# A change to a kernel

A Trainium2 kernel in raw Bass. Each change is traced through the code before it is run; then its result is given, and at the end why.

## The inputs

From the reference program:

~~~python
kernel_name = 'mk_lm_tower_d1_tok_ids1024_r4_c5c45f'
~~~

The reference program's inputs, by name, type and shape:

~~~text
x: int32 [64, 128]
L0_tok_token_table: float32 [12500, 128]
L0_tok_op_table: float32 [10, 128]
L0_tok_var_table: float32 [10, 128]
L0_tok_const_table: float32 [10, 128]
L0_tok_struct_table: float32 [10, 128]
L0_tok_special_table: float32 [12460, 128]
L0_attn_W_qkv: float32 [256, 768]
L0_attn_b_qkv: float32 [768]
L0_attn_W_proj: float32 [256, 256]
L0_attn_b_proj: float32 [256]
L0_ffn_sim_matrix: float32 [256, 16]
L0_ffn_gates: float32 [16]
L0_ffn_q_proj: float32 [16, 256, 128]
L0_ffn_k_proj: float32 [16, 256, 128]
L0_ffn_v_proj: float32 [16, 256, 128]
L0_ffn_o_proj: float32 [16, 128, 256]
~~~

## The kernel

This version passes the check below. Parts that the changes do not touch are left out, as marked.

~~~python
from contextlib import ExitStack
import concourse.bass as bass
from concourse import mybir
F32 = mybir.dt.float32
F32R = mybir.dt.float32r
I32 = mybir.dt.int32
U32 = mybir.dt.uint32
ALU = mybir.AluOpType
ACT = mybir.ActivationFunctionType
AX_X = mybir.AxisListType.X
P = 128
LN_EPS = 1e-5
NORM_EPS = 1e-12
DEN_EPS = 1e-6
MASKED = -1.0e30
P1_STEPS = ["ln1_stats", "ln1_moments", "ln2_stats", "ln2_moments", "roots_in", "roots", "centers", "x1_normed", "x1_turned", "x1_T", "x1_lo", "qk_product", "v_product", "qk_negative", "qk_exp", "v_copied",
            "phi", "phi_q_turned", "kv_product", "phi_q_T", "kv_masked", "attn_sums", "attn_den", "attn_z",
            "attn", "h2", "x2_normed", "x2_turned", "x2_T", "logits_product"]
GATE_STEPS = ["gate_scaled", "earlier_rows", "rank_product", "ranks", "position_index"]
P2_STEPS = ["pair_turned", "pair_hi", "pair_lo", "pair_product", "pair_copied"]
DENSE_STEPS = ["dense_stats", "dense_moments", "dense_eps", "dense_root", "dense_x2", "dense_turned", "dense_hi",
               "dense_lo"]
# ... lines 23 to 26 left out
    def __init__(self, c, j=None, turns=None):
        self.c, self.j = c, j
        self.p, self.q = c % 2, c % 4
        self.t = c if j is None else j * 4 + c
        self.half = c // 2 if j is None else j * 2 + c // 2
        self.quarter = c // 4 if j is None else j + c // 4
        self.turns, self.eighth = turns, None
        if turns is not None or j is None:
            self.eighth = c // 8 if j is None else turns + c // 8
    def shift(self, k):
        return Tile(self.c + k, self.j, self.turns)
    @property
    def exists(self):
        return self.j is not None or self.c >= 0
    def inside(self, n):
        return self.j is not None or 0 <= self.c < n
def run(eng, step, first, last, low, high, turn=4):
    for c in range(first, low):
        step(Tile(c))
    with eng.Fori(0, (high + 1 - low) // turn) as j:
        for k in range(turn):
            step(Tile(low + k, j) if turn == 4 else Tile(low + k, j * 2, j))
    for c in range(high + 1, last + 1):
        step(Tile(c))
def build(nc, x_turned, embed, W_qkv, b_qkv, W_proj, b_proj, sim_matrix, gates, q_proj, k_proj, v_proj, o_proj, out):
    T, B = x_turned.shape
    C = embed.shape[1]
    CH = C // P
    E = gates.shape[0]
    HD = q_proj.shape[2]
    Y = 3 * HD
    D = 16
    HG = P // D
    G = C // P
    KVW = P + 2
    NUMW = P + HG
    HALF_SCALE = float(HD) ** -0.25
    REGION = (B + 1) * T
    PAIR_TILES = 2 * B + E
    WEIGHTS_FROM, DUMMIES_FROM = 7, 20
    QUAD = 4
    GROUPS = [(t, QUAD) for t in range(0, B - 8, QUAD)] + [(t, 2) for t in range(B - 8, B, 2)]
    N_ROOTS = B + 3
    N_X2, N_RAW = 10, 4
    LAST_STEP = B + 3
    BIAS_LOW = 32
    OSLOT = E // 2
    POOL_SLOTS = (0, 3, 6)
    DVE_SLOTS = [s for s in range(OSLOT) if s not in POOL_SLOTS]
    N_POOLED = 2 * len(POOL_SLOTS) - 2
    assert T == P and HD == P and C == 2 * P and E == 16 and B == 4 * E and PAIR_TILES % 8 == 0
    sorted_x = nc.dram_tensor("sorted_x", [E * REGION + E * P, C], F32, kind="Internal").ap()
    sorted_y = nc.dram_tensor("sorted_y", [PAIR_TILES * P, Y], F32, kind="Internal").ap()
    h2_rows = nc.dram_tensor("h2_rows", [B, T, C], F32, kind="Internal").ap()
    with ExitStack() as ctx:
        def sb(name, shape, dt=F32):
            return ctx.enter_context(nc.sbuf_tensor(name, shape, dt))
        def sem(name):
            return ctx.enter_context(nc.semaphore(name))
        def sems(name, n):
            return [sem(f"{name}{i}") for i in range(n)]
        ident = sb("ident", [P, P])
        x1T = sb("x1T", [P, C])
        causal, earlier = x1T[:, 0:P], x1T[:, P:2 * P]
        head_mask = sb("head_mask", [P, P])
        head_of_row = sb("head_of_row", [P, HG])
        ones = sb("ones", [P, P])
        ones_r = sb("ones_r", [P, P], F32R)
        earlier_r = sb("earlier_r", [P, P], F32R)
        ident_r = sb("ident_r", [P, P], F32R)
        causal_r = sb("causal_r", [P, P], F32R)
        zeros = sb("zeros", [P, C])
        minus_half = sb("minus_half", [P, E])
        eps = sb("eps", [P, 3])
        expert_no = sb("expert_no", [P, E])
        region_start = sb("region_start", [P, E])
        tile_no = sb("tile_no", [P, 2])
        tile_row = sb("tile_row", [P, 2])
        waiter = sb("waiter", [P, 8])
        bias = sb("bias", [P, 3 * C], F32R)
        gate_bias = sb("gate_bias", [P, E])
        gate_tmp = sb("gate_tmp", [P, E])
        ids = sb("ids", [P, B], U32)
        w_attn = sb("w_attn", [P, CH, 3 * C])
        wq = [sb(f"wq_{n}", [P, E, CH, Y], F32R) for n in ("hi", "lo")]
        wo = [sb(f"wo_{n}", [P, E, C], F32R) for n in ("hi", "lo")]
# ... lines 113 to 117 left out
        h4 = sb("h4", [P, 4, C])
        h2 = [sb(f"h2_{p}", [P, C]) for p in range(2)]
        stats = sb("stats", [P, 4, 6])
        moments = sb("moments", [P, N_ROOTS, 2, 2])
        roots_in = sb("roots_in", [P, N_ROOTS, 3])
        roots = sb("roots", [P, N_ROOTS, 3])
# ... lines 124 to 130 left out
        pqT = sb("pqT", [P, G, P])
        kvm = sb("kvm", [P, G, NUMW])
        den = sb("den", [P, G, HG])
        zden = sb("zden", [P, G, HG])
        attn = sb("attn", [P, C])
        scaled = sb("scaled", [P, QUAD, E])
        top = sb("top", [P, B, 8])
# ... lines 138 to 158 left out
        before = sb("before", [P, E])
# ... lines 160 to 201 left out
        banks = [ctx.enter_context(nc.psum_tensor(f"bank{b}", [P, 512], F32)) for b in range(8)]
        ps_x1, ps_qk, ps_v, ps_pq, ps_kvb, ps_sumb, ps_x2, ps_gate = banks
        ps_kv = ps_kvb[:, 0:G * KVW].rearrange("p (g n) -> p g n", g=G)
        ps_sums = ps_sumb[:, 0:G * NUMW].rearrange("p (g n) -> p g n", g=G)
# ... lines 206 to 212 left out
        done = {s: sem(s) for s in P1_STEPS + GATE_STEPS + P2_STEPS + DENSE_STEPS + P3_STEPS}
        rows_gathered = sems("rows_gathered", 4)
        scattered = sems("scattered", N_X2)
        h2_stored = sems("h2_stored", 2)
# ... lines 217 to 230 left out
        consts_base = sem("consts_base")
        consts_ready = sem("consts_ready")
        setup_v = sem("setup_v")
        setup_own = sem("setup_own")
# ... lines 235 to 247 left out
        dense_product = sem("dense_product")
        dense_added = sem("dense_added")
        dense_stored = sem("dense_stored")
        pairs_placed = sem("pairs_placed")
        y_filled = sem("y_filled")
        pairs_gathered = sems("pairs_gathered", 2)
        h2_loaded = sems("h2_loaded", 2)
        stored = sems("stored", 2)
        o_product = sem("o_product")
        o_scaled = sem("o_scaled")
        o_pooled = sem("o_pooled")
        o_added = sem("o_added")
        N_CONSTS = 15
        def quad_done(eng, step, g):
            if g >= 0:
                eng.wait_ge(done[step], g + 1)
        def group_at(last):
            for g, (first, n) in enumerate(GROUPS):
                if first + n - 1 == last:
                    return g
            return None
        def group_of(t):
            return next(g for g, (first, n) in enumerate(GROUPS) if first <= t < first + n)
        def groups_ended(t):
            return sum(first + n - 1 <= t for first, n in GROUPS)
        def scatters_at(step):
            tiles = []
            for first, n in GROUPS:
                at = first + n + 3
                late = first + n > B - 12
                tiles += [t for t in range(first, first + n)
                          if step == at + ((t - first) * n // QUAD // 2 if late else t - first)]
            return tiles
        def rows_before(g):
            return sum(n + 1 for _, n in GROUPS[:g])
        def over_quad(t, n):
            return t[:, :].unsqueeze(1).broadcast_to([P, n, E])
        def over_experts(t, n):
            return t.unsqueeze(2).broadcast_to([P, n, E])
        def weights_at(i):
            n = i - WEIGHTS_FROM
            return [n] if 0 <= n < 3 * E else []
        def o_weight_at(i):
            return 3 * E + i.c - 8 if i.j is None and 8 <= i.c < 8 + E else None
        def scatter_done(eng, t):
            if t >= 0:
                eng.wait_ge(scattered[t % N_X2], 32 * (t // N_X2) + 32)
        def after(eng, step, tile):
            if tile.exists:
                eng.wait_ge(done[step] if isinstance(step, str) else step, tile.t + 1)
        def landed_half(eng, by_parity, tile, dmas=1):
            if tile.exists:
                eng.wait_ge(by_parity[tile.p], tile.half * (16 * dmas) + 16 * dmas)
        def landed_quarter(eng, by_four, tile, dmas=1):
            if tile.exists:
                eng.wait_ge(by_four[tile.q], tile.quarter * (16 * dmas) + 16 * dmas)
        def rows_landed(eng, t):
            eng.wait_ge(rows_gathered[t % 4], 16 * (t // 4 + 1))
        def product_done(eng, tile, s):
            if tile.exists:
                eng.wait_ge(o_product, tile.t * OSLOT + s + 1)
        def scaled_done(eng, tile, s, part=1):
            if tile.exists:
                eng.wait_ge(o_scaled, tile.t * 2 * len(POOL_SLOTS) + 2 * POOL_SLOTS.index(s) + part + 1)
        def pooled_done(eng, tile, s):
            if tile.exists:
                eng.wait_ge(o_pooled, tile.t * N_POOLED + max(2 * POOL_SLOTS.index(s), 1))
        def o_bank(tile, s):
            return ps_o[(tile.t * OSLOT + s) % len(ps_o)]
        def added_done(eng, tile, s, n=1):
            if tile.exists:
                eng.wait_ge(o_added, tile.t * (2 * len(DVE_SLOTS)) + 2 * DVE_SLOTS.index(s) + 1 + n)
        def y_landed(eng, tile):
            if tile.exists:
                eng.wait_ge(y_stored[tile.c % 8 // 2], tile.eighth * 16 + 16)
        def run1(eng, step):
            for c in range(-7, LAST_STEP + 1):
                step(Tile(c))
        def run2(eng, step):
            for c in range(-8, PAIR_TILES + 1):
                step(Tile(c))
        def run3(eng, step):
            for c in range(-4, B + 1):
                step(Tile(c))
        def fill_regions(eng, half):
            eng.wait_ge(fill_ready, 1)
            n = E // 2
            at = nc.values_load_multi_w_load_instructions(
                fill_i[0:1, half * n:(half + 1) * n], engines=(eng.engine,), min_val=0, max_val=E * REGION - P,
                skip_runtime_bounds_check_because="a region's start and at most B * T counted rows")[1]
            for row in at:
                eng.dma_start(sorted_x[bass.ds(row, P), :], zeros[:, :]).then_inc(regions_filled, 16)
        def every_tile(eng, step):
            step(0, True)
            with eng.Fori(1, B) as t:
                step(t, False)
        def branch(eng, sorted_way, dense_way):
            eng.wait_ge(tables_ready, 1)
            flag = eng.value_load(flag_i[0:1, 0:1], min_val=0, max_val=1)
            with eng.If(flag < 1):
                sorted_way()
            with eng.Else():
                dense_way()
        def quarter_of(split_weights, n):
            if n >= 3 * E:
                return split_weights[1][:, n - 3 * E, :]
            e, part = n // 3, n % 3
            return split_weights[0][:, e, :, part * HD:(part + 1) * HD]
        def like(n):
            buf = raw[n % N_RAW]
            return buf if n >= 3 * E else buf.rearrange("p (c n) -> p c n", c=CH)
        def load_weight(sp, n):
            if n >= N_RAW:
                sp.wait_ge(weights_lo, n - N_RAW + 1)
            if n >= 3 * E:
                src = o_proj[n - 3 * E]
            else:
                src = (q_proj, k_proj, v_proj)[n % 3][n // 3].rearrange("(c p) h -> p c h", p=P)
            sp.dma_start(like(n), src).then_inc(raw_loaded[n % N_RAW], 16)
        def weight_hi(act, n):
            act.wait_ge(raw_loaded[n % N_RAW], 16 * (n // N_RAW) + 16)
            act.copy(quarter_of((wq[0], wo[0]), n), like(n)).then_inc(weights_hi, 1)
        def weight_lo(dve, n):
            dve.wait_ge(weights_hi, n + 1)
            dve.tensor_tensor(quarter_of((wq[1], wo[1]), n), like(n), quarter_of((wq[0], wo[0]), n).bitcast(F32),
                              ALU.subtract).then_inc(weights_lo, 1)
        block = ctx.enter_context(nc.Block())
        @block.sync
        def _(sp):
            sp.dma_start(ids[:, :], x_turned).then_inc(ids_loaded, 16)
            sp.wait_ge(bias_cleared, 1)
            for n in (0, BIAS_LOW):
                sp.dma_start(bias_raw[n:n + 1, :], b_qkv.unsqueeze(0)).then_inc(inputs_loaded, 16)
            sp.dma_start(gate_tmp[:, :], gates.partition_broadcast(P)).then_inc(inputs_loaded, 16)
            sp.dma_start(sim[:, :, :], sim_matrix.rearrange("(c p) e -> p c e", p=P)).then_inc(inputs_loaded, 16)
            def step1(i):
                if 0 <= i.c - DUMMIES_FROM < E:
                    n = i.c - DUMMIES_FROM
                    if n == 0:
                        sp.wait_ge(consts_ready, N_CONSTS)
                    sp.dma_start(sorted_x[E * REGION + n * P:E * REGION + (n + 1) * P, :], zeros[:, :]
                                 ).then_inc(dummies_zeroed, 16)
                for n in weights_at(i.c):
                    load_weight(sp, n)
                tile = i.shift(2)
                if tile.inside(B):
                    after(sp, "h2", tile)
                    sp.dma_start(h2_rows[tile.t], h2[tile.p][:, :]).then_inc(h2_stored[tile.p], 16)
            run1(sp, step1)
            for p in range(2):
                sp.wait_ge(h2_stored[p], 16 * (B // 2))
            fill_regions(sp, 0)
            sp.wait_ge(regions_filled, 16 * E)
# ... lines 401 to 439 left out
                def token_tile(t, first):
                    if not first:
                        sp.wait_ge(done["dense_x2"], t)
                    sp.dma_start(row_x[:, 1, :], h2_rows[t]).then_inc(dense_loaded, 16)
                    sp.wait_ge(dense_added, t * E + E)
                    sp.dma_start(sorted_y[bass.ds(t * T, T), :], row_y[:, 0, :]).then_inc(dense_stored, 16)
# ... lines 446 to 449 left out
            def step3(i):
                tile = i.shift(1)
                if tile.inside(B):
                    added_done(sp, tile.shift(-2), DVE_SLOTS[0], 0)
                    sp.dma_start(row_x[:, tile.p, :], h2_rows[tile.t]).then_inc(h2_loaded[tile.p], 16)
                tile = i.shift(-1)
                if tile.inside(B):
                    after(sp, "out_sum", tile)
                    sp.dma_start(out[tile.t], row_x[:, 2 + tile.p, :]).then_inc(stored[tile.p], 16)
# ... lines 459 to 462 left out
        def _(pool):
            def offsets(index):
                return bass.IndirectOffsetOnAxis(ap=index, axis=0)
            def gather_rows(tile):
                if tile.inside(B):
                    pool.indirect_dma_start(out=h[tile.c % 8], out_offset=None, in_=embed,
                                            in_offset=offsets(ids[:, tile.c:tile.c + 1])
                                            ).then_inc(rows_gathered[tile.q], 16)
            pool.memset(bias_raw, 0.0).then_inc(bias_cleared, 1)
            pool.memset(ident[:, :], 0.0).then_inc(ident_ready, 1)
            pool.memset(moments[:, :, :, :], 1.0).then_inc(moments_set, 1)
            pool.wait_ge(ident_ready, 1)
            pool.affine_select(out=ident[:, :], in_=ident[:, :], compare_op=ALU.not_equal, fill=1.0, base=0,
                               pattern=[[-1, P]], channel_multiplier=1).then_inc(ident_ready, 1)
            pool.memset(causal, 0.0).then_inc(consts_base, 1)
            pool.memset(head_mask[:, :], 1.0).then_inc(consts_base, 1)
            pool.memset(head_of_row[:, :], 1.0).then_inc(consts_base, 1)
            pool.memset(earlier, 1.0).then_inc(consts_base, 1)
            pool.memset(ones[:, :], 1.0).then_inc(consts_ready, 1)
            pool.memset(minus_half[:, :], -0.5).then_inc(consts_ready, 1)
            pool.wait_ge(ids_loaded, 16)
            gather_rows(Tile(0))
            pool.memset(zeros[:, :], 0.0).then_inc(consts_ready, 1)
            pool.memset(vx[:, :, :], 1.0).then_inc(consts_ready, 1)
            pool.memset(eps[:, 0:2], LN_EPS).then_inc(consts_ready, 1)
            pool.memset(eps[:, 2:3], NORM_EPS).then_inc(consts_ready, 1)
            pool.memset(before_rows[:, :, :].bitcast(F32), 0.0).then_inc(consts_ready, 1)
            pool.iota(expert_no[:, :], pattern=[[1, E]], base=0, channel_multiplier=0,
                      allow_small_or_imprecise_dtypes=True).then_inc(consts_ready, 1)
            pool.iota(tile_no[:, :], pattern=[[P, 2]], base=0, channel_multiplier=1,
                      allow_small_or_imprecise_dtypes=True).then_inc(consts_ready, 1)
            pool.iota(tile_row[:, :], pattern=[[P * P, 2]], base=0, channel_multiplier=P,
                      allow_small_or_imprecise_dtypes=True).then_inc(consts_ready, 1)
            pool.iota(region_start[:, :], pattern=[[REGION, E]], base=0, channel_multiplier=0,
                      allow_small_or_imprecise_dtypes=True).then_inc(consts_ready, 1)
            pool.wait_ge(consts_base, 4)
            pool.affine_select(out=causal, in_=causal, compare_op=ALU.is_ge, fill=MASKED, base=0,
                               pattern=[[-1, P]], channel_multiplier=1).then_inc(consts_ready, 1)
            pool.affine_select(out=earlier, in_=earlier, compare_op=ALU.is_ge, fill=0.0, base=-1,
                               pattern=[[1, P]], channel_multiplier=-1).then_inc(consts_ready, 1)
            hm = head_mask[:, :].rearrange("p (h d) -> p h d", d=D)
            pool.affine_select(out=hm, in_=hm, compare_op=ALU.is_ge, fill=0.0, base=0,
                               pattern=[[-D, HG], [0, D]], channel_multiplier=1).then_inc(consts_base, 1)
            pool.affine_select(out=head_of_row[:, :], in_=head_of_row[:, :], compare_op=ALU.is_ge, fill=0.0,
                               base=0, pattern=[[-D, HG]], channel_multiplier=1).then_inc(consts_base, 1)
            pool.wait_ge(consts_base, 6)
            pool.affine_select(out=hm, in_=hm, compare_op=ALU.is_ge, fill=0.0, base=D - 1,
                               pattern=[[D, HG], [0, D]], channel_multiplier=-1).then_inc(consts_ready, 1)
            pool.affine_select(out=head_of_row[:, :], in_=head_of_row[:, :], compare_op=ALU.is_ge, fill=0.0,
                               base=D - 1, pattern=[[D, HG]], channel_multiplier=-1).then_inc(consts_ready, 1)
            pool.wait_ge(consts_ready, N_CONSTS)
            waits_taken = [0]
            def take_wait():
                n = waits_taken[0] % 8
                waits_taken[0] += 1
                pool.tensor_tensor(waiter[:, n:n + 1], ones[:, 0:1], ones[:, 0:1], ALU.add)
            first_gathers = {-5: (1,), -4: (2,), -3: (3, 4)}
            def step1(i):
                row = i.c + 4
                if 0 <= row < N_ROOTS:
                    pool.wait_ge(done["roots_in"], row + 1)
                    pool.tensor_tensor(roots[:, row, :], roots_in[:, row, :], minus_half[:, 0:3], ALU.pow
                                       ).then_inc(done["roots"], 1)
                if i.c == -1:
                    pool.wait_ge(setup_v, 4)
                    pool.tensor_tensor(sim_inv[:, :], sim_norm[:, :], minus_half[:, :], ALU.pow
                                       ).then_inc(setup_p, 1)
                for t in first_gathers.get(i.c, (i.c + 7,) if i.c >= -2 else ()):
                    gather_rows(Tile(t))
                for t in scatters_at(i.c):
                    quad_done(pool, "position_index", group_of(t))
                    for n in range(2):
                        if n and len(scatters_at(i.c)) == 1 and i.shift(2).inside(B):
                            after(pool, "h2", i.shift(2))
                        pool.indirect_dma_start(out=sorted_x, out_offset=offsets(position_u[:, t, n:n + 1]),
                                                in_=x2[t % N_X2], in_offset=None
                                                ).then_inc(scattered[t % N_X2], 16)
            run1(pool, step1)
            def sorted_way():
# ... lines 542 to 544 left out
                for e in range(1, E):
                    if e > 2:
                        pool.wait_ge(pairs_placed, count - 1)
                    pool.tensor_scalar(term[e % 2], rows, float(e * REGION), y_step[:, e:e + 1],
                                       ALU.is_ge, ALU.mult).then_inc(pairs_placed, 1)
                    pool.wait_ge(pairs_placed, count + 1)
                    pool.tensor_tensor(total, rows if e == 1 else total, term[e % 2], ALU.add
# ... lines 552 to 557 left out
                def token_tile(t, first):
                    pool.wait_ge(done["dense_moments"], t + 1)
                    pool.tensor_tensor(roots_in[:, 0, 0:1], moments[:, 0, 0, 1:2], eps[:, 0:1], ALU.add
                                       ).then_inc(done["dense_eps"], 1)
                    pool.wait_ge(done["dense_eps"], t + 1)
                    pool.tensor_tensor(roots[:, 0, 0:1], roots_in[:, 0, 0:1], minus_half[:, 0:1], ALU.pow
                                       ).then_inc(done["dense_root"], 1)
# ... lines 565 to 606 left out
        def _(act):
            act.dma_start(w_attn[:, :, :], W_qkv.rearrange("(c p) n -> p c n", p=P)).then_inc(attn_loaded, 16)
            act.wait_ge(inputs_loaded, 64)
            act.activation(gate_bias[:, :], gate_tmp[:, :], ACT.Exp, scale=-1.0).then_inc(setup_a, 1)
            act.copy(bias[:, :], bias_raw).then_inc(setup_a, 1)
            act.wait_ge(attn_loaded, 16)
            act.copy(w_attn_s[0], w_attn[:, :, :]).then_inc(setup_a, 1)
            act.wait_ge(consts_ready, N_CONSTS)
            act.copy(earlier_r[:, :], earlier)
            act.copy(ident_r[:, :], ident[:, :])
            act.copy(causal_r[:, :], causal)
            act.copy(ones_r[:, :], ones[:, :]).then_inc(setup_a, 1)
            def step1(i):
                tile = i.shift(3)
                if tile.inside(B):
                    after(act, "qk_product", tile)
                    act.activation(qk_neg[:, :], ps_qk[:, :], ACT.Relu, scale=-1.0
                                   ).then_inc(done["qk_negative"], 1)
                    after(act, "qk_negative", tile)
                    after(act, "phi", tile.shift(-1))
                    act.activation(qk_e[:, :], qk_neg[:, :], ACT.Exp, scale=-1.0).then_inc(done["qk_exp"], 1)
                tile = i.shift(4)
                if tile.inside(B):
                    t = tile.c
                    after(act, "x1_turned", tile.shift(-1))
                    after(act, "centers", tile)
                    act.activation(x1[:, :], h[t % 8], ACT.Identity, scale=roots[:, t, 0:1],
                                   bias=centers[:, t, 0:1]).then_inc(done["x1_normed"], 1)
                tile = i.shift(1)
                if tile.inside(B):
                    t = tile.c
                    scatter_done(act, t - N_X2)
                    after(act, "centers", tile.shift(3))
                    act.activation(x2[t % N_X2], h2[tile.p][:, :], ACT.Identity, scale=roots[:, t + 3, 1:2],
                                   bias=centers[:, t + 3, 1:2]).then_inc(done["x2_normed"], 1)
                tile = i.shift(3)
                if tile.inside(B):
                    after(act, "v_product", tile)
                    after(act, "kv_product", tile.shift(-1))
                    act.copy(vx[:, :, 0:P], ps_v[:, 0:C].rearrange("p (g n) -> p g n", g=G)
                             ).then_inc(done["v_copied"], 1)
                tile = i.shift(4)
                if tile.inside(B):
                    after(act, "x1_turned", tile)
                    after(act, "v_product", tile.shift(-1))
                    act.copy(x1T_s[0], ps_x1[:, 0:C]).then_inc(done["x1_T"], 1)
                tile = i.shift(3)
                if tile.inside(B):
                    after(act, "phi_q_turned", tile)
                    after(act, "attn_sums", tile.shift(-1))
                    act.copy(pqT[:, :, :].rearrange("p g t -> p (g t)"), ps_pq[:, 0:C]
                             ).then_inc(done["phi_q_T"], 1)
                tile = i.shift(1)
                if tile.inside(B):
                    after(act, "x2_turned", tile)
                    after(act, "logits_product", tile.shift(-1))
                    act.copy(x2T[:, :], ps_x2[:, 0:C]).then_inc(done["x2_T"], 1)
                for n in weights_at(i.c):
                    weight_hi(act, n)
# ... lines 666 to 686 left out
            def dense_way():
                act.wait_ge(weights_v, 2)
                act.activation(gates_shifted, gates_shifted, ACT.Exp).then_inc(weights_a, 1)
                for e in range(E):
                    weight_hi(act, 3 * E + e)
                def token_tile(t, first):
                    act.wait_ge(done["dense_turned"], t + 1)
                    act.copy(split[0][0][:, :, :].rearrange("p c t -> p (c t)"), ps_turn[0][:, 0:C]
                             ).then_inc(done["dense_hi"], 1)
                every_tile(act, token_tile)
            branch(act, sorted_way, dense_way)
            def scale_slot(tile, s):
                k = POOL_SLOTS.index(s)
                if k == 0:
                    after(act, "o_weights", tile)
                    added_done(act, tile.shift(-1), DVE_SLOTS[0], 1)
                pooled_done(act, tile.shift(-1), s)
                product_done(act, tile, s)
                part, ps = o_part[k], o_bank(tile, s)
                for j in range(2):
                    e = 2 * s + j
                    act.mul(part[:, j, :], ps[:, j * C:(j + 1) * C], rwo[tile.p][:, e:e + 1]).then_inc(o_scaled, 1)
# ... lines 709 to 744 left out
        def _(dve):
            def attn_weights_split():
                dve.wait_ge(setup_a, 3)
                dve.tensor_tensor(w_attn_s[1], w_attn[:, :, :], w_attn_s[0].bitcast(F32), ALU.subtract
                                  ).then_inc(setup_v, 1)
            def bias_split():
                dve.wait_ge(setup_a, 2)
                last_row = slice(BIAS_LOW, BIAS_LOW + 1)
                dve.tensor_tensor(bias[last_row, :], bias_raw[last_row, :], bias[last_row, :].bitcast(F32),
                                  ALU.subtract).then_inc(setup_v, 1)
            def gates_formed():
                dve.tensor_scalar(gate_tmp[:, :], gate_bias[:, :], 1.0, None, ALU.add).then_inc(setup_own, 1)
                dve.wait_ge(setup_own, 1)
                dve.reciprocal(gate_bias[:, :], gate_tmp[:, :]).then_inc(setup_own, 1)
                dve.wait_ge(setup_t, 1)
                dve.tensor_scalar(sim_norm[:, :], ps_gate[:, 0:E], NORM_EPS, None, ALU.add).then_inc(setup_v, 1)
            def gate_columns_scaled():
                dve.wait_ge(setup_p, 1)
                dve.scalar_tensor_tensor(simn[:, :, :], sim[:, :, :], float(C) ** -0.5,
                                         sim_inv[:, :].unsqueeze(1).broadcast_to([P, CH, E]), ALU.mult, ALU.mult
                                         ).then_inc(setup_v, 1)
            def row_stats(tile, slot):
                rows_landed(dve, tile.c)
                dve.bn_stats(stats[:, 2 * slot, :], h[tile.c % 8]).then_inc(done["ln1_stats"], 1)
            dve.wait_ge(inputs_loaded, 64)
            dve.tensor_tensor(sim_sq[:, :, :], sim[:, :, :], sim[:, :, :], ALU.mult).then_inc(setup_v, 1)
            dve.wait_ge(moments_set, 1)
            gate_at = {}
            def gate_count(what):
                gate_at[what] = gate_at["all"] = gate_at.get("all", 0) + 1
                return 1
            def gate_wait(what):
                dve.wait_ge(gate_own, gate_at[what])
# ... lines 778 to 798 left out
            def experts_numbered(g):
# ... lines 800 to 808 left out
                dve.tensor_tensor(is_one[:, 0:n, :], numbers, top_at[:, tiles, 0:1].broadcast_to([P, n, E]),
                                  ALU.is_equal)
                dve.tensor_tensor(is_two[:, 0:n, :], numbers, top_at[:, tiles, 1:2].broadcast_to([P, n, E]),
                                  ALU.is_equal).then_inc(gate_own, gate_count(f"is_two {g}"))
            def rows_counted(g):
# ... lines 814 to 829 left out
            def rows_placed(g):
# ... lines 831 to 835 left out
                quad_done(dve, "ranks", g)
                dve.tensor_tensor(picked[:, 0, 0:n, :], ranks[:, 0:n, :], is_one[:, 0:n, :], ALU.mult
                                  ).then_inc(gate_own, gate_count("place_one"))
                dve.tensor_tensor(picked[:, 1, 0:n, :], ranks[:, 0:n, :], is_two[:, 0:n, :], ALU.mult
                                  ).then_inc(gate_own, gate_count("place_two"))
                gate_wait("place_one")
                dve.tensor_reduce(pair_in_x[:, tiles, 0], picked[:, 0, 0:n, :], AX_X, ALU.add)
                gate_wait("place_two")
                dve.tensor_reduce(pair_in_x[:, tiles, 1], picked[:, 1, 0:n, :], AX_X, ALU.add
                                  ).then_inc(gate_own, gate_count("position"))
                gate_wait("position")
                dve.tensor_copy(position_u[:, tiles, :], pair_in_x[:, tiles, :]).then_inc(done["position_index"], 1)
            def step1(i):
                x1_tile, attn_tile, phi_tile, ln1_tile, stats_tile = [i.shift(n) for n in (4, 2, 3, 5, 6)]
                row = i.c + 4
                if 0 <= row < N_ROOTS:
                    dve.wait_ge(done["roots"], row + 1)
                    dve.scalar_tensor_tensor(centers[:, row, :], moments[:, row, :, 0], -1.0, roots[:, row, 0:2],
                                             ALU.mult, ALU.mult).then_inc(done["centers"], 1)
                if i.c == -4:
                    bias_split()
                    dve.wait_ge(consts_ready, N_CONSTS)
                    row_stats(Tile(1), 0)
                    gates_formed()
                if i.c == 0:
                    gate_columns_scaled()
                for n in weights_at(i.c - 1):
                    weight_lo(dve, n)
                if phi_tile.inside(B):
                    after(dve, "kv_product", phi_tile.shift(-1))
                    after(dve, "qk_exp", phi_tile)
                    dve.scalar_tensor_tensor(phi[:, :], ps_qk[:, :], 0.0, qk_e[:, :], ALU.max, ALU.add
                                             ).then_inc(done["phi"], 1)
                if attn_tile.inside(B):
                    after(dve, "attn_sums", attn_tile)
                    dve.tensor_scalar(den[:, :, :], ps_sums[:, :, P:NUMW], DEN_EPS, None, ALU.add
                                      ).then_inc(done["attn_den"], 1)
                if attn_tile.inside(B):
                    after(dve, "attn_den", attn_tile)
                    dve.reciprocal(zden[:, :, :], den[:, :, :]).then_inc(done["attn_z"], 1)
                if attn_tile.inside(B):
                    after(dve, "attn_z", attn_tile)
                    dve.tensor_tensor(attn[:, :].rearrange("p (g h d) -> p g h d", g=G, d=D),
                                      ps_sums[:, :, 0:P].rearrange("p g (h d) -> p g h d", d=D),
                                      zden[:, :, :].unsqueeze(3).broadcast_to([P, G, HG, D]), ALU.mult
                                      ).then_inc(done["attn"], 1)
                if x1_tile.inside(B):
                    after(dve, "x1_T", x1_tile)
                    dve.tensor_tensor(x1T_s[1], ps_x1[:, 0:C], x1T_s[0].bitcast(F32), ALU.subtract
                                      ).then_inc(done["x1_lo"], 1)
                if ln1_tile.inside(B):
                    after(dve, "ln1_stats", ln1_tile)
                    dve.bn_aggr(moments[:, ln1_tile.c, 0, :], stats[:, 2 * i.p, :]).then_inc(done["ln1_moments"], 1)
                if attn_tile.inside(B):
                    landed_half(dve, h2_stored, attn_tile.shift(-2))
                    after(dve, "x2_normed", attn_tile.shift(-2))
                    after(dve, "attn", attn_tile)
                    dve.tensor_tensor(h2[attn_tile.p][:, :], h[attn_tile.c % 8], attn[:, :], ALU.add
                                      ).then_inc(done["h2"], 1)
                if phi_tile.inside(B):
                    after(dve, "attn_sums", phi_tile.shift(-1))
                    after(dve, "kv_product", phi_tile)
                    dve.tensor_tensor(kvm[:, :, 0:P], ps_kv[:, :, 0:P],
                                      head_mask[:, :].unsqueeze(1).broadcast_to([P, G, P]), ALU.mult)
                    dve.tensor_tensor(kvm[:, :, P:NUMW], ps_kv[:, :, P:P + 1].broadcast_to([P, G, HG]),
                                      head_of_row[:, :].unsqueeze(1).broadcast_to([P, G, HG]), ALU.mult
                                      ).then_inc(done["kv_masked"], 1)
                if attn_tile.inside(B):
                    after(dve, "h2", attn_tile)
                    dve.bn_stats(stats[:, 2 * i.p + 1, :], h2[attn_tile.p][:, :]).then_inc(done["ln2_stats"], 1)
                    after(dve, "ln2_stats", attn_tile)
                    dve.bn_aggr(moments[:, attn_tile.c + 3, 1, :], stats[:, 2 * i.p + 1, :]
                                ).then_inc(done["ln2_moments"], 1)
                row = i.c + 5
                if 0 <= row < N_ROOTS:
                    after(dve, "ln1_moments", Tile(min(row, B - 1)))
                    after(dve, "ln2_moments", attn_tile)
                    dve.tensor_scalar(roots_in[:, row, 0:2], moments[:, row, :, 1], LN_EPS, None, ALU.add)
                    dve.tensor_scalar(roots_in[:, row, 2:3], moments[:, row, 1, 1:2], LN_EPS * NORM_EPS / C, None,
                                      ALU.add).then_inc(done["roots_in"], 1)
                for back, piece in ((3, rows_placed), (2, rows_counted), (1, experts_numbered), (0, experts_chosen)):
                    g = group_at(i.c - back)
                    if g is not None:
                        piece(g)
                if i.c == -5:
# ... lines 921 to 925 left out
            def link(ins):
                chain[0] += 1
                ins.then_inc(table_v, 1)
                dve.wait_ge(table_v, chain[0])
# ... lines 930 to 936 left out
            link(dve.tensor_copy(tiles_f[:, :], tiles_i[:, :]))
            link(dve.tensor_tensor_scan(tiles_cum[:, :], ones[:, 0:E], tiles_f[:, :], 0.0, ALU.mult, ALU.add))
            def over_tiles(t):
                return t[:, :].unsqueeze(1).broadcast_to([P, 2, E])
            link(dve.tensor_tensor(full[:, 0, :, :], over_tiles(tiles_cum),
                                   tile_no[:, :].unsqueeze(2).broadcast_to([P, 2, E]), ALU.is_le))
            link(dve.tensor_tensor(full[:, 1, :, :], full[:, 0, :, :], over_tiles(tiles_f), ALU.mult))
            link(dve.tensor_reduce(n_full[:, :, :], full[:, :, :, :], AX_X, ALU.add))
            link(dve.scalar_tensor_tensor(tab_tmp[:, 0:2], n_full[:, 1, :], float(-P), tile_row[:, :],
                                          ALU.mult, ALU.add))
            dve.tensor_scalar(tab[:, :, 0], n_full[:, 0, :], float(E - 1), None, ALU.min)
            link(dve.scalar_tensor_tensor(tab[:, :, 1], n_full[:, 0, :], float(REGION), tab_tmp[:, 0:2],
# ... lines 949 to 959 left out
            def routing_part(n):
                buf = (routing[:, :, :], wide[0])[n // 2 % 2]
                numbers = expert_no[:, :].unsqueeze(1).broadcast_to([P, B, E])
                dve.wait_ge(weights_v, 8 + n)
                if n == 4:
                    dve.tensor_tensor(routing[:, :, :], routing[:, :, :], wide[0], ALU.add).then_inc(routed, 1)
                elif n % 2 == 0:
                    dve.tensor_tensor(buf, numbers, top_two_f[:, :, n // 2:n // 2 + 1].broadcast_to([P, B, E]),
                                      ALU.is_equal).then_inc(weights_v, 1)
                else:
                    dve.tensor_tensor(buf, buf, pair_w[:, :, n // 2:n // 2 + 1].broadcast_to([P, B, E]), ALU.mult
                                      ).then_inc(weights_v, 1)
            def sorted_way():
# ... lines 973 to 983 left out
                dve.wait_ge(weights_a, 1)
                dve.tensor_tensor(gap[:, :], pair_w[:, :, 1], gates_open[:, :], ALU.mult).then_inc(weights_v, 1)
                dve.wait_ge(weights_v, 6)
                dve.tensor_scalar(gates_open[:, :], gap[:, :], 1.0, None, ALU.add).then_inc(weights_v, 1)
                dve.wait_ge(weights_v, 7)
                dve.reciprocal(pair_w[:, :, 0], gates_open[:, :]).then_inc(routed_v, 1)
                dve.wait_ge(routed_v, 1)
                dve.tensor_tensor(pair_w[:, :, 1], pair_w[:, :, 0], gap[:, :], ALU.mult).then_inc(weights_v, 1)
                def step2(i):
                    tile = i.shift(2)
# ... lines 994 to 1009 left out
            def dense_way():
# ... lines 1011 to 1013 left out
                def then(ins):
                    own[0] += 1
                    ins.then_inc(routed_v, 1)
                    dve.wait_ge(routed_v, own[0])
# ... lines 1018 to 1038 left out
                def token_tile(t, first):
# ... lines 1040 to 1042 left out
                    dve.wait_ge(dense_loaded, t * 16 + 16)
                    dve.bn_stats(stats[:, 0, :], row_x[:, 1, :]).then_inc(done["dense_stats"], 1)
                    dve.wait_ge(done["dense_stats"], t + 1)
                    dve.tensor_copy(tab_tmp[:, 0:1], ones[:, 0:1])
                    dve.bn_aggr(moments[:, 0, 0, :], stats[:, 0, :]).then_inc(done["dense_moments"], 1)
                    dve.wait_ge(done["dense_root"], t + 1)
                    dve.tensor_scalar(row_x[:, 0, :], row_x[:, 1, :], moments[:, 0, 0, 0:1], roots[:, 0, 0:1],
                                      ALU.subtract, ALU.mult).then_inc(done["dense_x2"], 1)
                    dve.tensor_copy(rwo[0][:, :], now)
                    dve.wait_ge(done["dense_hi"], t + 1)
# ... lines 1053 to 1084 left out
            def step3(i):
# ... lines 1086 to 1096 left out
                if tile.inside(B):
                    after(dve, "probs", tile)
                    after(dve, "o_weights", tile.shift(-1))
                    dve.reciprocal(psumm[:, 1:2], psumm[:, 0:1]).then_inc(done["probs_rsum"], 1)
                if last.inside(B):
                    after(dve, "v_sum", last)
# ... lines 1103 to 1125 left out
                if tile.inside(B):
                    after(dve, "first_row", tile)
                    dve.scalar_tensor_tensor(qkv[tile.q][:, :], row_y[:, 2 * tile.p + 1, :],
                                             pair_w[:, bass.ds(tile.t, 1), 1:2].rearrange("p o n -> p (o n)"),
                                             qkv[tile.q][:, :], ALU.mult, ALU.add).then_inc(done["qkv_sum"], 1)
                if i.inside(B):
                    add_slot(i, DVE_SLOTS[4])
            run3(dve, step3)
        @block.tensor
        def _(pe):
            def product(ps, left, right):
                n = len(left[0])
                for c in range(n):
                    pe.matmul(ps, left[1][c], right[0][c], start=(c == 0), stop=False)
                    pe.matmul(ps, left[0][c], right[1][c], start=False, stop=False)
                    last = pe.matmul(ps, left[0][c], right[0][c], start=False, stop=(c == n - 1))
                return last
            def turn(ps, *pieces):
                for n, piece in enumerate(pieces):
                    last = pe.transpose(ps[:, n * P:(n + 1) * P], piece, ident[:, :])
                return last
            def halves(t):
                return [t[:, c * P:(c + 1) * P] for c in range(2)]
            pe.wait_ge(consts_ready, N_CONSTS)
            pe.wait_ge(setup_v, 1)
            for c in range(CH):
# ... lines 1152 to 1154 left out
            def attn_product(tile, ps, lo, hi, name):
                pe.matmul(ps[:, 0:hi - lo], ones_r[:, :], bias[:, lo:hi], start=True, stop=False)
                turned = [halves(x) for x in x1T_s]
                for c in range(CH):
                    for x, w, end in ((1, 0, False), (0, 1, False), (0, 0, c == CH - 1)):
                        last = pe.matmul(ps[:, 0:hi - lo], turned[x][c], w_attn_s[w][:, c, lo:hi], start=False,
                                         stop=end)
                last.then_inc(done[name], 1)
            def step1(i):
# ... lines 1164 to 1172 left out
                if tile.inside(B):
                    quad_done(pe, "ranks", groups_ended(i.c - 4) - 1)
                    after(pe, "attn", tile.shift(-1))
                    after(pe, "phi_q_T", tile)
                    after(pe, "kv_masked", tile)
                    for g in range(G):
                        last = pe.matmul(ps_sums[:, g, :], pqT[:, g, :], kvm[:, g, :], start=True, stop=True)
                    last.then_inc(done["attn_sums"], 1)
                if i.inside(B):
                    g = group_of(i.c)
# ... lines 1183 to 1205 left out
                    after(pe, "x2_normed", tile)
# ... lines 1207 to 1263 left out
                def token_tile(t, first):
                    if not first:
                        pe.wait_ge(dense_added, t * E)
                    pe.wait_ge(done["dense_x2"], t + 1)
                    turn(ps_turn[0], *halves(row_x[:, 0, :])).then_inc(done["dense_turned"], 1)
                    for e in range(E):
                        if e >= 4:
                            pe.wait_ge(dense_added, t * E + e - 3)
                        if e == 0:
                            pe.wait_ge(done["dense_lo"], t + 1)
                        product(ps_y[e % 4][:, 0:Y], [[w[:, c, :] for c in range(CH)] for w in split[0]],
                                [[w[:, e, c, :] for c in range(CH)] for w in wq]).then_inc(dense_product, 1)
# ... lines 1276 to 1279 left out
            def bank_before(s):
                n = s - len(ps_o)
                return n % OSLOT, 0 if n >= 0 else 1
            def o_slot(tile, s):
                user, back = bank_before(s)
                (scaled_done if user in POOL_SLOTS else added_done)(pe, tile.shift(-back), user)
                if s == 0:
                    after(pe, "aoT_lo", tile)
                two = [w[:, 2 * s:2 * s + 2, :].rearrange("p e c -> p (e c)") for w in wo]
                product(o_bank(tile, s)[:, :], [[a] for a in aoT[tile.p]], [[w] for w in two]).then_inc(o_product, 1)
            def step3(i):
                def slots(*numbers):
                    if i.inside(B):
                        for s in numbers:
                            o_slot(i, s)
# ... lines 1295 to 1320 left out
_TABLES = ["L0_tok_op_table", "L0_tok_var_table", "L0_tok_const_table", "L0_tok_struct_table",
           "L0_tok_special_table"]
_INS = ["x_turned", "embed_table", "L0_attn_W_qkv", "L0_attn_b_qkv", "L0_attn_W_proj",
        "L0_attn_b_proj", "L0_ffn_sim_matrix", "L0_ffn_gates", "L0_ffn_q_proj", "L0_ffn_k_proj",
        "L0_ffn_v_proj", "L0_ffn_o_proj"]
def kernel(**inputs):
# ... lines 1327 to 1336 left out
    for name in _INS:
        a = _np.ascontiguousarray(laid_out[name])
        arrays[f"in_{name}"] = a
        args.append(nc.dram_tensor(f"in_{name}", a.shape, _mybir.dt.from_np(a.dtype), kind="ExternalInput").ap())
    b, t = inputs["x"].shape
    c = 2 * inputs["L0_tok_token_table"].shape[1]
    args.append(nc.dram_tensor("out_h", (b, t, c), _mybir.dt.float32, kind="ExternalOutput").ap())
# ... lines 1344 to 1347 left out
~~~

## The check

Each version is built for the chip and then run in the instruction-level simulator with its race detector on. The run must end, and the outputs must be finite and agree with the reference within bounds. A version can fail by a data race, a semaphore race, a deadlock, NaN or inf, wrong values, a read of memory that it has not written, or a refusal by the build. The simulator fills memory that was never written with NaN and refuses most reads of bytes that still belong to an earlier tile.

## Change 1, to the kernel above

~~~diff
--- before.py
+++ after.py
@@ -97,7 +97,7 @@
         causal_r = sb("causal_r", [P, P], F32R)
         zeros = sb("zeros", [P, C])
         minus_half = sb("minus_half", [P, E])
-        eps = sb("eps", [P, 3])
+        eps = sb("eps", [P, 4])
         expert_no = sb("expert_no", [P, E])
         region_start = sb("region_start", [P, E])
         tile_no = sb("tile_no", [P, 2])
@@ -257,7 +257,7 @@
         o_scaled = sem("o_scaled")
         o_pooled = sem("o_pooled")
         o_added = sem("o_added")
-        N_CONSTS = 15
+        N_CONSTS = 16
         def quad_done(eng, step, g):
             if g >= 0:
                 eng.wait_ge(done[step], g + 1)
@@ -486,6 +486,7 @@
             pool.memset(vx[:, :, :], 1.0).then_inc(consts_ready, 1)
             pool.memset(eps[:, 0:2], LN_EPS).then_inc(consts_ready, 1)
             pool.memset(eps[:, 2:3], NORM_EPS).then_inc(consts_ready, 1)
+            pool.memset(eps[:, 3:4], DEN_EPS).then_inc(consts_ready, 1)
             pool.memset(before_rows[:, :, :].bitcast(F32), 0.0).then_inc(consts_ready, 1)
             pool.iota(expert_no[:, :], pattern=[[1, E]], base=0, channel_multiplier=0,
                       allow_small_or_imprecise_dtypes=True).then_inc(consts_ready, 1)
@@ -616,7 +617,14 @@
             act.copy(ident_r[:, :], ident[:, :])
             act.copy(causal_r[:, :], causal)
             act.copy(ones_r[:, :], ones[:, :]).then_inc(setup_a, 1)
+            def denominators(tile):
+                after(act, "attn_sums", tile)
+                after(act, "attn_z", tile.shift(-1))
+                act.activation(den[:, :, :], ps_sums[:, :, P:NUMW], ACT.Identity, bias=eps[:, 3:4]
+                               ).then_inc(done["attn_den"], 1)
             def step1(i):
+                if i.shift(2).inside(B):
+                    denominators(i.shift(2))
                 tile = i.shift(3)
                 if tile.inside(B):
                     after(act, "qk_product", tile)
@@ -845,6 +853,27 @@
                                   ).then_inc(gate_own, gate_count("position"))
                 gate_wait("position")
                 dve.tensor_copy(position_u[:, tiles, :], pair_in_x[:, tiles, :]).then_inc(done["position_index"], 1)
+            def attention_inverses(tile):
+                after(dve, "attn_den", tile)
+                dve.reciprocal(zden[:, :, :], den[:, :, :]).then_inc(done["attn_z"], 1)
+            def attention_formed(tile):
+                after(dve, "attn_z", tile)
+                dve.tensor_tensor(attn[:, :].rearrange("p (g h d) -> p g h d", g=G, d=D),
+                                  ps_sums[:, :, 0:P].rearrange("p g (h d) -> p g h d", d=D),
+                                  zden[:, :, :].unsqueeze(3).broadcast_to([P, G, HG, D]), ALU.mult
+                                  ).then_inc(done["attn"], 1)
+            def residual_added(tile):
+                landed_half(dve, h2_stored, tile.shift(-2))
+                after(dve, "x2_normed", tile.shift(-2))
+                after(dve, "attn", tile)
+                dve.tensor_tensor(h2[tile.p][:, :], h[tile.c % 8], attn[:, :], ALU.add).then_inc(done["h2"], 1)
+            def second_stats(tile):
+                after(dve, "h2", tile)
+                dve.bn_stats(stats[:, 2 * tile.p + 1, :], h2[tile.p][:, :]).then_inc(done["ln2_stats"], 1)
+            def second_moments(tile):
+                after(dve, "ln2_stats", tile)
+                dve.bn_aggr(moments[:, tile.c + 3, 1, :], stats[:, 2 * tile.p + 1, :]
+                            ).then_inc(done["ln2_moments"], 1)
             def step1(i):
                 x1_tile, attn_tile, phi_tile, ln1_tile, stats_tile = [i.shift(n) for n in (4, 2, 3, 5, 6)]
                 row = i.c + 4
@@ -859,26 +888,13 @@
                     gates_formed()
                 if i.c == 0:
                     gate_columns_scaled()
-                for n in weights_at(i.c - 1):
-                    weight_lo(dve, n)
                 if phi_tile.inside(B):
                     after(dve, "kv_product", phi_tile.shift(-1))
                     after(dve, "qk_exp", phi_tile)
                     dve.scalar_tensor_tensor(phi[:, :], ps_qk[:, :], 0.0, qk_e[:, :], ALU.max, ALU.add
                                              ).then_inc(done["phi"], 1)
                 if attn_tile.inside(B):
-                    after(dve, "attn_sums", attn_tile)
-                    dve.tensor_scalar(den[:, :, :], ps_sums[:, :, P:NUMW], DEN_EPS, None, ALU.add
-                                      ).then_inc(done["attn_den"], 1)
-                if attn_tile.inside(B):
-                    after(dve, "attn_den", attn_tile)
-                    dve.reciprocal(zden[:, :, :], den[:, :, :]).then_inc(done["attn_z"], 1)
-                if attn_tile.inside(B):
-                    after(dve, "attn_z", attn_tile)
-                    dve.tensor_tensor(attn[:, :].rearrange("p (g h d) -> p g h d", g=G, d=D),
-                                      ps_sums[:, :, 0:P].rearrange("p g (h d) -> p g h d", d=D),
-                                      zden[:, :, :].unsqueeze(3).broadcast_to([P, G, HG, D]), ALU.mult
-                                      ).then_inc(done["attn"], 1)
+                    attention_inverses(attn_tile)
                 if x1_tile.inside(B):
                     after(dve, "x1_T", x1_tile)
                     dve.tensor_tensor(x1T_s[1], ps_x1[:, 0:C], x1T_s[0].bitcast(F32), ALU.subtract
@@ -886,26 +902,23 @@
                 if ln1_tile.inside(B):
                     after(dve, "ln1_stats", ln1_tile)
                     dve.bn_aggr(moments[:, ln1_tile.c, 0, :], stats[:, 2 * i.p, :]).then_inc(done["ln1_moments"], 1)
-                if attn_tile.inside(B):
-                    landed_half(dve, h2_stored, attn_tile.shift(-2))
-                    after(dve, "x2_normed", attn_tile.shift(-2))
-                    after(dve, "attn", attn_tile)
-                    dve.tensor_tensor(h2[attn_tile.p][:, :], h[attn_tile.c % 8], attn[:, :], ALU.add
-                                      ).then_inc(done["h2"], 1)
                 if phi_tile.inside(B):
                     after(dve, "attn_sums", phi_tile.shift(-1))
                     after(dve, "kv_product", phi_tile)
                     dve.tensor_tensor(kvm[:, :, 0:P], ps_kv[:, :, 0:P],
                                       head_mask[:, :].unsqueeze(1).broadcast_to([P, G, P]), ALU.mult)
+                if attn_tile.inside(B):
+                    residual_added(attn_tile)
+                if phi_tile.inside(B):
                     dve.tensor_tensor(kvm[:, :, P:NUMW], ps_kv[:, :, P:P + 1].broadcast_to([P, G, HG]),
                                       head_of_row[:, :].unsqueeze(1).broadcast_to([P, G, HG]), ALU.mult
                                       ).then_inc(done["kv_masked"], 1)
                 if attn_tile.inside(B):
-                    after(dve, "h2", attn_tile)
-                    dve.bn_stats(stats[:, 2 * i.p + 1, :], h2[attn_tile.p][:, :]).then_inc(done["ln2_stats"], 1)
-                    after(dve, "ln2_stats", attn_tile)
-                    dve.bn_aggr(moments[:, attn_tile.c + 3, 1, :], stats[:, 2 * i.p + 1, :]
-                                ).then_inc(done["ln2_moments"], 1)
+                    second_stats(attn_tile)
+                for n in weights_at(i.c - 1):
+                    weight_lo(dve, n)
+                if attn_tile.inside(B):
+                    second_moments(attn_tile)
                 row = i.c + 5
                 if 0 <= row < N_ROOTS:
                     after(dve, "ln1_moments", Tile(min(row, B - 1)))
~~~

### Trace

1. Inventory, in diff order.
- `eps` grows from [P, 3] to [P, 4], 4 bytes per partition.
- `N_CONSTS` goes from 15 to 16.
- Pool gains one memset of `eps[:, 3:4]` that increments `consts_ready`.
- ACT gains `denominators`, which reads `ps_sums`, writes `den`, waits on `attn_sums` and `attn_z`, and increments `attn_den`. It is called first in ACT's `step1` for tile i+2.
- DVE gains five helpers: `attention_inverses`, `attention_formed`, `residual_added`, `second_stats`, `second_moments`.
- DVE's `step1` loses its early `weight_lo` loop, the `den` add, the in-line reciprocal, the in-line `attn` product, and the in-line h2 and stats code.
- In the last hunk, `residual_added` goes between the two `kvm` products, `second_stats` after them, then the `weight_lo` loop, then `second_moments`.

2. Does the constant count match? Increments of `consts_ready` on Pool: `ones`, `minus_half`, `zeros`, `vx`, `eps[:, 0:2]`, `eps[:, 2:3]`, the new `eps[:, 3:4]`, `before_rows` make 8. Four iotas make 12. The selects on `causal` and `earlier` make 14. The final selects on `hm` and `head_of_row` make 16. Printed waiters use the name `N_CONSTS`, so 16 is reachable and covers the new column. The waits in left-out lines are not visible.

3. Is the new ACT operand written before it is read? `bias=eps[:, 3:4]` is a [P, 1] SBUF operand, and ACT passes `act.wait_ge(consts_ready, N_CONSTS)` before any `step1`. The Trainium skill's ScalarE page gives `func(scale * in + bias)` with a per-partition pointer bias, and PSUM is readable by ScalarE. The output `den` is fp32 in SBUF. With Identity and the bias column set to `DEN_EPS`, the value is the same sum as before. Legal and ordered.

4. Is `den` safe across engines? The RAW is held by `after(dve, "attn_den", tile)` in `attention_inverses`. The WAR on the next tile is held by `after(act, "attn_z", tile.shift(-1))`, since the reciprocal that reads `den` increments `attn_z`. For tile 0 the shifted tile has c = -1, so `exists` is false and no wait is emitted. For tile 1 the wait is `attn_z >= 1`.

5. Which waits went with the removed DVE `den` block? It had `after(dve, "attn_sums", attn_tile)`. DVE now learns of `attn_sums` through `attn_den`, which ACT increments only after its own `attn_sums` wait. The ordering chain remains for anything on DVE that follows `attention_inverses`.

6. Where did the removed `attn` product go? The old code had, under `if attn_tile.inside(B)`, `after(dve, "attn_z", attn_tile)`, then the `tensor_tensor` into `attn` with `.then_inc(done["attn"], 1)`. The new body of that text is inside `def attention_formed(tile)`. A definition emits nothing, so the question is where it is called.

7. Searching the new `step1` on DVE in order, by the `+` and context lines:
- `weight_lo` is gone from the early position.
- `phi` is unchanged.
- `attention_inverses(attn_tile)` is called.
- `x1T_s[1]` is formed. One line lies between the two hunks (old 885, new 901). It is the unchanged `.then_inc(done["x1_lo"], 1)`.
- `ln1_moments` is unchanged.
- The first `kvm` product runs, then `residual_added(attn_tile)`, then the second `kvm` product.
- `second_stats(attn_tile)`, `weight_lo`, and `second_moments(attn_tile)` follow.

No call of `attention_formed` appears. The other four helpers are each called once.

8. Could a left-out line call it? The name is new in this diff, and lines outside the hunks are unchanged from a program in which the name did not exist. No unchanged line can call a helper that had no definition there. So `attention_formed` emits no instruction.

9. Could `done["attn"]` be raised elsewhere? The printed code has a single increment of it, the one now inside the uncalled helper. Its printed waiters are `residual_added` on DVE and `after(pe, "attn", tile.shift(-1))` on PE. Left-out lines are unchanged, and the baseline semantics of one increment per tile, `tile.t + 1`, leave no room for a second per-tile increment that would have kept the protocol meaningful.

10. First trips on DVE, by number. `run1` goes from c = -7.
- At c = -3, `phi_tile` is tile 0 and `attn_tile` is tile -1, which is not inside. DVE does `phi` and both `kvm` products for tile 0, and `kv_masked` becomes 1.
- At c = -2, `attn_tile` is tile 0. DVE forms `phi` for tile 1, and `attention_inverses` waits `attn_den >= 1`.
- On ACT at c = -2, `denominators` takes tile 0 and waits `attn_sums >= 1`. PE's product for tile 0 needs `phi_q_T >= 1` (ACT, c = -3) and `kv_masked >= 1` (DVE, c = -3). Its `attn` wait names tile -1 and is skipped. So these inputs are available, subject to the hidden part of PE's `step1`.
- `attn_z` becomes 1. DVE goes on to `x1_lo` of tile 2, the `ln1_moments` of tile 3, and the first `kvm` product for tile 1.
- `residual_added(Tile(0))` skips both shift(-2) waits (c = -2 does not exist) and emits `after(dve, "attn", tile)`, a wait for `attn >= 1`.

The semaphore is at 0 and nothing raises it. DVE stops there for ever.

11. What else stops? DVE never increments `h2`, so SP's `after(sp, "h2", tile)` for tile 0 never passes. `kv_masked` stays at 1, so PE's `attn_sums` for tile 1 never issues. PE would also wait `attn >= 1`. ACT at c = -1 waits `attn_sums >= 2`. Middle and last trips are not reached.

12. Does another fault come before that point? `attn` is never written, but its reader stands behind the wait that never passes, so no NaN read happens. ACT's read of the `ps_sums` bank in tile 0 follows `attn_sums >= 1`, and the DVE read of that bank is not emitted, so no two engines meet there. The moved `weight_lo` first acts at i.c = 8, past the stop. `second_stats` uses `2 * tile.p + 1`, and `tile` is i shifted by 2, so its parity equals `i.p`.

13. Weighing: the constant count, the new bias column and the `den` handshake hold. The one fault is certain on every schedule. The product that raises `done["attn"]` is defined in a helper that no line calls, while DVE waits for it in tile 0. The forecast is that the simulator stops with DVE blocked in step c = -2, a deadlock.

Verdict before the run: it deadlocks (chance of passing: 2 in 100).

### Result

The version deadlocked.

~~~text
DeadlockException: Deadlock detected!
simulate(): machine quiescent with 11 timeline(s) still parked — deadlock:
  The program has branches, so an instruction said to be still to come may never run.
  Core 0: DVE is stuck at I-8892 (TensorTensor, kernel.py:869): attn (Sem124) is 0 and must be >= 1. Nothing found on this core adds to it.
  Core 0: PE is stuck at I-15434 (EventSemaphore, just before kernel.py:1192): attn (Sem124) is 0 and must be >= 1. Nothing found on this core adds to it.
  Core 0: PL is stuck at I-2244 (TensorTensor, kernel.py:525): roots_in (Sem104) is 3 and must be >= 4. DVE I-8901 (TensorScalarPtr, kernel.py:927) would add 1, but comes 6 instructions after I-8892, where DVE is stuck; 63 more instructions would add to it.
  Core 0: SP is stuck at I-59 (DMACopy, kernel.py:395): h2 (Sem125) is 0 and must be >= 1. DVE I-8892 (TensorTensor, kernel.py:869) would add 1, but DVE is stuck at it; 63 more instructions would add to it.
  Core 0: ACT is stuck at I-4472 (EventSemaphore, just before kernel.py:623): attn_sums (Sem121) is 1 and mus
~~~

## Trying a fix

Steps 8 and 10 of the trace found this fault: DVE's I-8892 is the h2 sum in `residual_added`, held at `attn` 0 against 1. PE's `attn` wait has the same source. A repair must call `attention_formed` after `attention_inverses`, the product's former place.

~~~diff
--- before.py
+++ after.py
@@ -896,4 +896,5 @@
                 if attn_tile.inside(B):
                     attention_inverses(attn_tile)
+                    attention_formed(attn_tile)
                 if x1_tile.inside(B):
                     after(dve, "x1_T", x1_tile)
~~~

The call restores one `attn` increment per tile, before the h2 sum that waits for it and before PE's next sums. ACT's read of `ps_sums` still precedes DVE's read through `attn_den` and `attn_z`. The remaining risks were hidden by the stop: the later `weight_lo`, the split `kvm` products, and left-out users of the sums bank, now read by ACT too. The printed waits cover these, so passing is likely. Chance of passing: 87 in 100.

The patched version passed the check.

The run confirms that issuing the product restores `attn` and that no second fault which the check finds hid behind the stop; the patched version was not run on a chip. It cures the fault with one call, keeps the whole change, and issues no wait that the version before the change lacked: the wait for `attn_z` inside the helper stood ahead of the product there too. The forecast's "The printed waits cover these" goes too far: it includes "left-out users of the sums bank", whose waits are not printed, so for them only the passing run speaks.

## Why change 1 failed

The rule comes from the code and the message: a wait needs an increment that is actually issued, and a definition issues nothing. Before the change the product stood in line in `step1`, under `if attn_tile.inside(B)`, so each tile raised the semaphore ahead of its waiters.

A chip would be harmed too, since the Trainium skill's page on debugging hangs names unsatisfiable semaphore waits as a cause of a hang; not run.

The trace in hindsight. The trace's forecast was right, and by the real cause. Steps 7 and 8 decided it, and step 10 named the exact stop.

Recounted: 8 memsets, 4 iotas and 4 final selects on `consts_ready` give 16; `weight_lo` first acts at i.c = 8.

Step 9 partly rested on left-out lines for a second increment of `attn`, and the message settles it with "Nothing found on this core adds to it". Step 10 left PE's hidden lines open; the dump shows `attn_sums` at 1, so tile 0's product did issue. Step 2's doubt about left-out waits on `consts_ready` did not stop the patched version from passing.

To carry over. When a change moves in-line instructions into helper functions, match each helper to a call, and for every semaphore the moved block raised, confirm that issued instructions still raise it as often as its waiters need, and that none of them stands behind a wait that it must satisfy.
